# A change to a kernel

A Trainium2 kernel in raw Bass. Each change is traced through the code before it is run; then its result is given, and at the end why.

## The inputs

From the reference program:

~~~python
kernel_name = 'mk_adj_ffn_d1_adj_r2_2bd576'
~~~

The reference program's inputs, by name, type and shape:

~~~text
x: float32 [2048, 256]
adj: float32 [2048, 2048]
L0_gnn_Wq: float32 [256, 2048]
L0_gnn_Wk: float32 [256, 2048]
L0_gnn_Wv: float32 [256, 2048]
L0_gnn_Wout: float32 [2048, 256]
L0_ffn_gate_w: float32 [256, 8]
L0_ffn_gate_b: float32 [8]
L0_ffn_w1: float32 [8, 256, 1024]
L0_ffn_b1: float32 [8, 1024]
L0_ffn_w2: float32 [8, 1024, 256]
L0_ffn_b2: float32 [8, 256]
~~~

## The kernel

This version passes the check below. Parts that the changes do not touch are left out, as marked.

~~~python
from contextlib import ExitStack
import concourse.bass as bass
from concourse import mybir
ALU = mybir.AluOpType
ACT = mybir.ActivationFunctionType
F32 = mybir.dt.float32
F16 = mybir.dt.float16
U32 = mybir.dt.uint32
P = 128
BANK = 512
HALF = 1024
W_SCALE = 64.0
K_SCALE = 0.25
# ... lines 14 to 17 left out
EPS = 1e-5
SCORE_BANKS_FREE = 2
PT_BANKS = 2
PT_SLOTS = 4
BIAS_SLOTS = 2
OUT_BANKS = 2
PROJ_AHEAD = 8
STAGES = 8
def graph_attention_moe(nc, x, adj, wq, wk, wv, wout, gate_w, gate_b, w1, b1, w2, b2, out, bias_dram):
    N, D = x.shape
    H = wq.shape[1] // D
    E, _, F = w1.shape
    TOP = 2
    DC = D // P
# ... lines 32 to 39 stand in the diff
    assert H == 8 and C == H and RB == 256 and DC == 2 and GROUPS == 4 and NT == 16
    with ExitStack() as ctx:
        def sb(name, shape, dt):
            return ctx.enter_context(nc.sbuf_tensor(name, shape, dt))
        def sem(name):
            return ctx.enter_context(nc.semaphore(name))
        xT_hi = sb("xT_hi", [P, DC, RB], F16)
        xT_lo = sb("xT_lo", [P, DC, RB], F16)
# ... lines 48 to 54 left out
        kT_hi, kT_lo = k_mem[:, 0], k_mem[:, 1]
# ... lines 56 to 58 left out
        logits = sb("logits", [P, 2, N], F32)
        bias = sb("bias", [P, 2, N], F32)
        adj_raw = sb("adj_raw", [P, 2, N], F32)
        pT_hi = sb("pT_hi", [P, PT_SLOTS, BANK], F16)
        pT_lo = sb("pT_lo", [P, PT_SLOTS, BANK], F16)
        rows = sb("rows", [P, NT, D], F32)
        out_lo = sb("out_lo", [P, 2, D], F32)
        out_sum = sb("out_sum", [P, D], F32)
        ident = sb("ident", [P, P], F32)
        ones = sb("ones", [P, P], F32)
        x_raw = sb("x_raw", [P, 2, D], F32)
        x_norm = sb("x_norm", [P, 2, D], F32)
        stats = sb("stats", [P, 2, 6], F32)
        mv = sb("mv", [P, 2, 2], F32)
        ln_v = sb("ln_v", [P, 2], F32)
        ln_r = sb("ln_r", [P, 2], F32)
        ln_t = sb("ln_t", [P, 2], F32)
        ln_u = sb("ln_u", [P, 2], F32)
        ln_w = sb("ln_w", [P, 2], F32)
        ln_rstd = sb("ln_rstd", [P, 2], F32)
        minus_half = sb("minus_half", [P, 2], F32)
        x2_sum = sb("x2_sum", [P, D], F32)
# ... lines 81 to 95 left out
        wts_all = sb("wts_all", [P, TOP], F32)
        b1T = sb("b1T", [P, TOP * FC], F32)
        stage_mem = [logits[:].rearrange("p a n -> p (a n)"), bias[:].rearrange("p a n -> p (a n)")]
        stage = [stage_mem[i // 4][:, (i % 4) * HALF:(i % 4 + 1) * HALF] for i in range(STAGES)]
        w_flat = w_parts[:].rearrange("p a b c n -> p (a b c n)")
        EW = TOP * DC * F
        w1_hi, w1_lo = (w_flat[:, i * EW:(i + 1) * EW].rearrange("p (e k f) -> p e k f", e=TOP, k=DC) for i in range(2))
        w2_hi, w2_lo = (w_flat[:, i * EW:(i + 1) * EW].rearrange("p (e j d) -> p e j d", e=TOP, j=FC) for i in (2, 3))
        x2_norm = w_flat[:, 4 * EW:6 * EW].bitcast(F32).rearrange("p (t d) -> p t d", t=NT)
        x2T_hi, x2T_lo = qT_hi, qT_lo
        hid = adj_raw[:, 0, 0:2 * TOK].rearrange("p (b n) -> p b n", b=2)
        b2_rows = adj_raw[0:1, 1, 0:TOP * D].rearrange("p (e d) -> p e d", e=TOP)
        b2_mix = adj_raw[0:1, 1, TOP * D:(TOP + 2) * D].rearrange("p (e d) -> p e d", e=2)
        b1_rows = adj_raw[0:TOP * FC, 1, HALF:HALF + P]
# ... lines 110 to 112 left out
        Y0 = 2
        def bank(b):
            return psum[:, b]
# ... lines 116 to 118 left out
        stage_loaded = [sem(f"stage_loaded{i}") for i in range(STAGES)]
        gate_loaded = sem("gate_loaded")
        consts_made = sem("consts_made")
        ln_steps = sem("ln_steps")
        x_normed = sem("x_normed")
        x2_summed = sem("x2_summed")
        b2_all_ready = sem("b2_all_ready")
        xT_ready = sem("xT_ready")
        xT_hi_ready = sem("xT_hi_ready")
# ... lines 128 to 133 stand in the diff
        scores_ready = sem("scores_ready")
        logits_ready = sem("logits_ready")
        negmax_ready = sem("negmax_ready")
        probs_ready = sem("probs_ready")
# ... lines 138 to 143 left out
        rows_added = sem("rows_added")
# ... lines 145 to 149 left out
        pooled_ready = sem("pooled_ready")
        gate_steps = sem("gate_steps")
        gate_mm = sem("gate_mm")
        gate_exp = sem("gate_exp")
# ... lines 154 to 159 stand in the diff
        b2_ready = sem("b2_ready")
        b2_steps = sem("b2_steps")
        stats_made = sem("stats_made")
        stats_joined = sem("stats_joined")
        b1T_copied = sem("b1T_copied")
        b2_added = sem("b2_added")
        hid_ready = sem("hid_ready")
        gelu_ready = sem("gelu_ready")
# ... lines 168 to 173 stand in the diff
        x_pos = x.rearrange("(s p c) d -> s p c d", s=2, p=P)
        out_pos = out.rearrange("(s p c) d -> s p c d", s=2, p=P)
# ... lines 176 to 215 stand in the diff
            return tile.rearrange("p (c r) -> p c r", c=C)
        def by_column(tile):
# ... lines 218 to 220 left out
        def _(sp):
            def load_rows(h):
                src = x_rows[:, 2 * h:2 * h + 2] if isinstance(h, int) else x_rows[:, bass.ds(2 * h, 2)]
# ... lines 224 to 234 stand in the diff
                sp.dma_start(rows_pos[s], x_pos[s]).then_inc(rows_loaded, 16)
            sp.dma_start(gw[:], gate_w.rearrange("(k p) e -> p k e", p=P)).then_inc(gate_loaded, 16)
            sp.dma_start(gb[:], gate_b.rearrange("(a e) -> a e", a=1)).then_inc(gate_loaded, 16)
            sp.wait_ge(x_normed, 2)
# ... lines 239 to 261 left out
            load_bias(H - 1)
            sp.wait_ge(experts_picked, 1)
            sp.wait_ge(pT_ready, 4 * H * NT)
# ... lines 265 to 285 stand in the diff
            nc.gpsimd.memset(ones[:], 1.0).then_inc(consts_made, 1)
            nc.gpsimd.memset(minus_half[:], -0.5).then_inc(consts_made, 1)
            nc.gpsimd.memset(x2_sum[:], 0.0).then_inc(consts_made, 1)
# ... lines 289 to 325 stand in the diff
        PROJ = 4 * C
        def projected(c, k2, n):
            src = bank(3 * k2 + n if n < 3 else OUT0 + k2).rearrange("p (k n) -> p k n", k=2)
# ... lines 329 to 341 stand in the diff
                    project_out(pair, n)
# ... lines 343 to 348 stand in the diff
        @block.tensor
        def _(pe):
            def three(o, a_hi, a_lo, b_hi, b_lo, first, last):
                nc.tensor.matmul(o, a_hi, b_hi, start=first, stop=False)
                nc.tensor.matmul(o, a_hi, b_lo, start=False, stop=False)
                return nc.tensor.matmul(o, a_lo, b_hi, start=False, stop=last)
            def transpose_rows(b, two_tiles, normed, hold=False):
                pe.wait_ge(x_normed, normed)
                for tt in range(2):
                    for k in range(DC):
                        mm = nc.tensor.transpose(bank(b)[:, k * RB + tt * P:k * RB + tt * P + P],
                                                 two_tiles[:, tt, k * P:(k + 1) * P], ident[:])
                mm.then_inc(xT_ready, 1)
            def project(h, pair, k2):
                base = h * PROJ + pair * 8
# ... lines 364 to 370 stand in the diff
                            cols = bass.ds(c * RB + d * P, P)
                            mm = three(bank(b)[:, d * RB:(d + 1) * RB], w_hi[:, n, k, cols], w_lo[:, n, k, cols],
                                       xT_hi[:, k], xT_lo[:, k], k == 0, k == DC - 1)
# ... lines 374 to 380 stand in the diff
                        mm = three(bank(OUT0 + k2)[:, s * D:(s + 1) * D],
                                   vT_hi[:, k2, d, s * P:(s + 1) * P], vT_lo[:, k2, d, s * P:(s + 1) * P],
                                   wo_hi[:, wr, :], wo_lo[:, wr, :], d == 0, d == DC - 1)
                mm.then_inc(proj_ready, 1)
# ... lines 385 to 394 left out
            def transpose_probs(g, par, group):
                pe.wait_ge(pT_split, group + 1)
                for b in range(4):
                    mm = nc.tensor.transpose(bank(PT0 + g % 2)[:, b * P:(b + 1) * P],
                                             logits[:, par, g * BANK + b * P:g * BANK + (b + 1) * P], ident[:])
                mm.then_inc(pT_ready, 1)
            def weigh(g, par, group):
                pe.wait_ge(pT_split, group + 1 + PT_BANKS)
                for b in range(4):
                    t = 4 * g + b
                    sl = slice(b * P, (b + 1) * P)
                    nc.tensor.matmul(bank(OUT0 + par), pT_hi[:, g, sl], vo[:, t].rearrange("p a d -> p (a d)"),
                                     start=(t == 0), stop=False)
                    mm = nc.tensor.matmul(bank(OUT0 + par)[:, D:2 * D], pT_lo[:, g, sl], vo[:, t, 0],
                                          start=False, stop=(t == NT - 1))
                mm.then_inc(pT_used, 1)
            pe.wait_ge(consts_made, 5)
            transpose_rows(0, x_norm, 2)
            def head(h, last):
                u2, g4, ub = h * (2 * NT), h * (4 * NT), h * NT
                pe.wait_ge(logits_ready, u2 + SCORE_BANKS_FREE)
                pe.wait_ge(pT_split, g4 + PT_BANKS)
                pe.wait_ge(xT_split, h + 1)
                own_wait(pe)
# ... lines 419 to 426 stand in the diff
                pe.wait_ge(proj_split, h * PROJ + PROJ + PROJ_AHEAD)
                pe.wait_ge(probs_ready, ub + 1)
                for g in range(2):
                    transpose_probs(g, 0, g4 + g)
                with pe.Fori(1, NT // 2) as pair:
                    i = 2 * pair
                    for k2 in range(2):
                        for g in range(GROUPS):
# ... lines 435 to 438 left out
                            else:
                                if g == 2:
                                    pe.wait_ge(probs_ready, ub + i + k2)
                                transpose_probs(g - 2, 1 - k2, group + 2)
# ... lines 443 to 521 stand in the diff
                act.wait_ge(xT_ready, ready)
                nc.scalar.activation(dst, bank(b).rearrange("p (k n) -> p k n", k=DC), ACT.Copy).then_inc(xT_hi_ready, 1)
            def copy_proj(base, c, n):
                k2 = n // 4
                act.wait_ge(proj_ready, base + n + 1)
                src, dst, _, scale = projected(c, k2, n % 4)
                nc.scalar.activation(dst, src, ACT.Copy, scale=scale).then_inc(proj_hi_ready, 1)
            def exp_row(par, unit):
                act.wait_ge(negmax_ready, unit + 1 + BIAS_SLOTS)
                nc.scalar.activation(logits[:, par], logits[:, par], ACT.Exp, bias=negmax[:, par:par + 1],
                                     scale=1.0, accum_out=rowsum[:, par:par + 1]).then_inc(probs_ready, 1)
            def copy_pT(g, group):
                act.wait_ge(pT_used, group + 1)
                act.wait_ge(pT_ready, group + 1)
                nc.scalar.activation(pT_hi[:, g], bank(PT0 + g % 2), ACT.Copy).then_inc(pT_hi_ready, 1)
            def copy_out(par, unit, group_end):
                act.wait_ge(pT_used, group_end + PT_SLOTS)
                act.wait_ge(rows_added, unit + 1)
                nc.scalar.activation(out_lo[:, par], bank(OUT0 + par)[:, D:2 * D], ACT.Copy).then_inc(out_lo_ready, 1)
            def split_hi(i):
                _, st, hi, _ = piece(i)
                act.wait_ge(*piece_loaded(i))
# ... lines 544 to 551 stand in the diff
            act.sem_inc(negmax_ready, BIAS_SLOTS)
            act.sem_inc(pT_used, PT_SLOTS)
            act.sem_inc(rows_added, OUT_BANKS)
            act.sem_inc(proj_split, PROJ_AHEAD)
            def head(h, first, last):
# ... lines 557 to 566 left out
                with act.Fori(1, NT // 2) as pair:
                    i = 2 * pair
                    for k2 in range(2):
                        at = g4 + 4 * i + (4 * k2 - 8)
                        copy_pT(2, at + 2)
                        exp_row(1 - k2, ub + i + (k2 - 1))
                        copy_pT(3, at + 3)
# ... lines 574 to 604 stand in the diff
            act.sem_inc(hid_split, 2)
            act.sem_inc(hid_used, 4)
            act.sem_inc(y_added, 4)
            nc.scalar.preload_act_table(ACT.Gelu)
            def gelu(q, n):
                act.wait_ge(hid_ready, q * TOP * FC + n + 1)
                act.wait_ge(hid_split, q * TOP * FC + n + 1)
                nc.scalar.activation(hid[:, n % 2], bank(n % 2), ACT.Gelu, bias=b1T[:, n:n + 1],
                                     scale=1.0 / W_SCALE).then_inc(gelu_ready, 1)
# ... lines 614 to 624 stand in the diff
            with act.Fori(1, NQ) as q:
                for n in range(TOP * FC):
                    gelu(q, n)
        @block.vector
        def _(dve):
# ... lines 630 to 639 stand in the diff
                nc.vector.bn_stats(stats[:, slot], src).then_inc(stats_made, 1)
# ... lines 641 to 655 stand in the diff
                return of[:, t] if isinstance(t, int) else of[:, bass.ds(t, 1)].rearrange("p a d -> p (a d)")
            def split_xT(b, hi, lo, ready):
                dve.wait_ge(xT_hi_ready, ready)
                nc.vector.tensor_tensor(lo, bank(b).rearrange("p (k n) -> p k n", k=DC), hi,
                                        ALU.subtract).then_inc(xT_split, 1)
            def split_proj(base, c, n):
                dve.wait_ge(proj_hi_ready, base + n + 1)
                src, hi, lo, scale = projected(c, n // 4, n % 4)
                nc.vector.scalar_tensor_tensor(lo, src, scale, hi, ALU.mult, ALU.subtract).then_inc(proj_split, 1)
# ... lines 665 to 680 left out
            def split_pT(g, group):
                dve.wait_ge(pT_hi_ready, group + 1)
                nc.vector.tensor_tensor(pT_lo[:, g], bank(PT0 + g % 2), pT_hi[:, g], ALU.subtract).then_inc(pT_split, 1)
# ... lines 684 to 693 left out
            def mask(t, par, stored):
                dve.wait_ge(adj_loaded[par], 8 * (t - par) + 16)
                if stored:
                    dve.wait_ge(bias_stored[par], 8 * (t - par))
                nc.vector.tensor_scalar(by_position(bias[:, par]), by_column(adj_raw[:, par]), 0.0, MASKED,
                                        ALU.is_equal, ALU.mult).then_inc(mask_made, 1)
            def head(h, first, last):
# ... lines 701 to 705 left out
                def finish(t, par):
                    add_rows(par, ub + t, u3 + 3 * t, t)
                    if last:
                        dve.wait_ge(rows_added, ub + t + 1 + OUT_BANKS)
# ... lines 710 to 715 stand in the diff
                        at = g4 + 4 * i + (4 * k2 - 8)
                        bias_half(1, 1 - k2, u2 + 2 * i + (2 * k2 - 2), None)
# ... lines 718 to 723 left out
                        split_pT(3, at + 3)
                        split_pT(0, at + 4)
# ... lines 726 to 735 stand in the diff
                            split_proj(h * PROJ + pair * 8, 2 * pair + n // 4, n)
                bias_half(0, 0, u2, bias_there(0, 0))
                bias_half(1, 0, u2, None)
                if first:
                    mask(2, 0, True)
# ... lines 741 to 748 stand in the diff
                    steps(NT - 2, 1, 0)
                elif last:
                    steps(2, 0, 1)
                    with dve.Fori(2, NT // 2) as pair:
                        steps(2 * pair, 0, 2)
# ... lines 754 to 796 stand in the diff
            nc.vector.max(top_v[:], gate[:]).then_inc(gate_steps, 1)
# ... lines 798 to 822 stand in the diff
                dve.wait_ge(gelu_ready, q * NH + n + 1 + 2)
                nc.vector.tensor_copy(pT_hi[:, n % 4], hid[:, n % 2]).then_inc(hid_hi_ready, 1)
                dve.wait_ge(hid_hi_ready, q * NH + n + 1)
# ... lines 826 to 846 stand in the diff
    import concourse.bacc as bacc
# ... lines 848 to 862 left out
~~~

## The check

Each version is built for the chip and then run in the instruction-level simulator with its race detector on. The run must end, and the outputs must be finite and agree with the reference within bounds. A version can fail by a data race, a semaphore race, a deadlock, NaN or inf, wrong values, a read of memory that it has not written, or a refusal by the build. The simulator fills memory that was never written with NaN and refuses most reads of bytes that still belong to an earlier tile.

## Change 1, to the kernel above

~~~diff
--- before.py
+++ after.py
@@ -32,8 +32,9 @@
     NT = N // P
     C = N // (N // H)
     RB = N // H
-    PAIRS = NT // 2
     FC = F // P
+    EQ = 4
+    NE = 2 * EQ * TOP
     TOK = 512
     NQ = N // TOK
     GROUPS = N // BANK
@@ -128,6 +129,7 @@
         xT_split = sem("xT_split")
         w_hi_ready = sem("w_hi_ready")
         w_split = sem("w_split")
+        wo_split = sem("wo_split")
         proj_ready = sem("proj_ready")
         proj_hi_ready = sem("proj_hi_ready")
         proj_split = sem("proj_split")
@@ -154,6 +156,7 @@
         experts_picked = sem("experts_picked")
         weights_bcast = sem("weights_bcast")
         b_loaded = sem("b_loaded")
+        e_loaded = [sem(f"e_loaded{i}") for i in range(NE)]
         e_hi_ready = sem("e_hi_ready")
         e_split = sem("e_split")
         b1T_ready = sem("b1T_ready")
@@ -168,6 +171,7 @@
         hid_hi_ready = sem("hid_hi_ready")
         hid_split = sem("hid_split")
         hid_used = sem("hid_used")
+        y_ready = sem("y_ready")
         y_added = sem("y_added")
         stored = sem("stored")
         x_rows = x.rearrange("(t p) d -> p t d", p=P)
@@ -176,40 +180,47 @@
         adj_pos = adj.rearrange("(s p c) m -> c s p m", s=2, p=P)
         rows_pos = [rows[:].rearrange("p (c s) d -> p s c d", s=2)[:, s] for s in range(2)]
         PC = 2 * RB
-        pieces = [(wout, 0, DC)]
-        pieces += [(w, b * PC, PC) for b in range(N // PC) for w in (wv, wk, wq)]
+        pieces = [(w, b * PC, PC) for b in range(N // PC) for w in (wk, wv, wq)]
+        pieces.insert(2, (wout, 0, DC))
         pieces += [(wout, j, min(4, H * DC - j)) for j in range(DC, H * DC, 4)]
         NW = len(pieces)
+        NWO = sum(w is wout for w, _, _ in pieces)
+        def stage_of(i):
+            return i if i < STAGES else i % (STAGES // 2)
         def piece(i):
             w, at, n = pieces[i]
             if w is wout:
                 src = wout[at * P:(at + n) * P, :].rearrange("(j p) d -> p j d", p=P)
-                st = stage[i % STAGES][:, 0:n * D].rearrange("p (j d) -> p j d", j=n)
+                st = stage[stage_of(i)][:, 0:n * D].rearrange("p (j d) -> p j d", j=n)
                 return src, st, wo_hi[:, at:at + n], wo_lo[:, at:at + n]
-            m = (i - 1) % 3
+            m = (wk, wv, wq).index(w)
             src = w[:, at:at + n].rearrange("(k p) m -> p k m", p=P)
-            st = stage[i % STAGES].rearrange("p (k m) -> p k m", k=DC)
+            st = stage[stage_of(i)].rearrange("p (k m) -> p k m", k=DC)
             return src, st, w_hi[:, m, :, at:at + n], w_lo[:, m, :, at:at + n]
         def piece_loaded(i):
-            return stage_loaded[i % STAGES], 16 * (i // STAGES + 1)
-        HF = F // 2
-        HJ = FC // 2
-        NE = 4 * TOP
+            return stage_loaded[stage_of(i)], 16 * sum(stage_of(j) == stage_of(i) for j in range(i + 1))
+        def piece_split(i):
+            same = sum((w is wout) == (pieces[i][0] is wout) for w, _, _ in pieces[:i + 1])
+            return (wo_split if pieces[i][0] is wout else w_split), same
+        QF, QJ = F // EQ, FC // EQ
         def expert_piece(i, picked=None):
-            e, half, second = i // 4, i % 4 // 2, i % 2
+            e, quarter, second = i // (2 * EQ), i % (2 * EQ) // 2, i % 2
+            st = stage[i // 2][:, (i % 2) * BANK:(i % 2 + 1) * BANK]
             src = None
             if second:
-                st = stage[i].rearrange("p (j d) -> p j d", j=HJ)
+                st = st.rearrange("p (j d) -> p j d", j=QJ)
                 if picked:
-                    src = w2[bass.ds(picked[e], 1), half * HF:(half + 1) * HF].rearrange("a (j p) d -> p (a j) d", p=P)
-                return src, st, w2_hi[:, e, half * HJ:(half + 1) * HJ], w2_lo[:, e, half * HJ:(half + 1) * HJ]
-            st = stage[i].rearrange("p (k f) -> p k f", k=DC)
-            cols = slice(half * HF, (half + 1) * HF)
+                    rows_of = slice(quarter * QF, (quarter + 1) * QF)
+                    src = w2[bass.ds(picked[e], 1), rows_of].rearrange("a (j p) d -> p (a j) d", p=P)
+                js = slice(quarter * QJ, (quarter + 1) * QJ)
+                return src, st, w2_hi[:, e, js], w2_lo[:, e, js]
+            st = st.rearrange("p (k f) -> p k f", k=DC)
+            cols = slice(quarter * QF, (quarter + 1) * QF)
             if picked:
                 src = w1[bass.ds(picked[e], 1), :, cols].rearrange("a (k p) f -> p (a k) f", p=P)
             return src, st, w1_hi[:, e, :, cols], w1_lo[:, e, :, cols]
-        def expert_loaded(i):
-            return stage_loaded[i], 16 * (len(range(i, NW, STAGES)) + 1)
+        def expert_split(n, second):
+            return 2 * (n // QJ) + 1 + second
         def own_wait(engine):
             engine.sem_inc(waited, 1)
         def by_position(tile):
@@ -224,11 +235,12 @@
                 sp.dma_start(x_raw[:], src).then_inc(x_loaded, 16)
             load_rows(0)
             for i in range(NW):
-                if i >= STAGES:
-                    sp.wait_ge(w_split, i - STAGES + 1)
+                before = [j for j in range(i) if stage_of(j) == stage_of(i)]
+                if before:
+                    sp.wait_ge(*piece_split(before[-1]))
                 src, st, _, _ = piece(i)
                 sp.dma_start(st, src).then_inc(piece_loaded(i)[0], 16)
-                if i == 3:
+                if i == STAGES - 1:
                     for t in range(2):
                         sp.dma_start(adj_raw[:, t], adj_pos[0, t]).then_inc(adj_loaded[t], 16)
             for s in range(2):
@@ -265,21 +277,24 @@
             sp.wait_ge(logits_ready, 2 * H * NT + 2)
             picked = [sp.value_load(top_i[0:1, e:e + 1], min_val=0, max_val=E - 1) for e in range(TOP)]
             for i in range(NE):
-                if i == 2:
+                src, st, _, _ = expert_piece(i, picked)
+                sp.dma_start(st, src).then_inc(e_loaded[i], 16)
+                if i == 0:
                     for e in range(TOP):
                         sp.dma_start(b1_rows[e * FC:(e + 1) * FC, :],
                                      b1[bass.ds(picked[e], 1)].rearrange("a (j p) -> (a j) p", p=P)
                                      ).then_inc(b_loaded, 16)
                         sp.dma_start(b2_rows[:, e], b2[bass.ds(picked[e], 1)]).then_inc(b_loaded, 16)
-                src, st, _, _ = expert_piece(i, picked)
-                sp.dma_start(st, src).then_inc(stage_loaded[i], 16)
-            with sp.Fori(0, NQ) as q:
+            with sp.Fori(0, NQ - 1) as q:
                 sp.wait_ge(y_added, 4 * q + 8)
                 own_wait(sp)
                 for s in range(2):
                     sp.dma_start(out_pos[s, :, bass.ds(2 * q, 2), :], rows_pos[s][:, bass.ds(2 * q, 2), :]
                                  ).then_inc(stored, 16)
-            sp.wait_ge(stored, 32 * NQ)
+            for t in range(NT - 4, NT):
+                sp.wait_ge(y_added, t + 5)
+                sp.dma_start(out_pos[t % 2, :, t // 2, :], rows[:, t]).then_inc(stored, 16)
+            sp.wait_ge(stored, 32 * (NQ - 1) + 64)
         @block.gpsimd
         def _(pool):
             nc.gpsimd.memset(ident[:], 0.0).then_inc(consts_made, 1)
@@ -289,37 +304,30 @@
             pool.wait_ge(consts_made, 4)
             nc.gpsimd.affine_select(out=ident[:], in_=ident[:], compare_op=ALU.not_equal, fill=1.0, base=0,
                                     pattern=[[-1, P]], channel_multiplier=1).then_inc(consts_made, 1)
-            def inverse_std(cols, joined, base):
-                pool.wait_ge(stats_joined, joined)
-                own_wait(pool)
-                nc.gpsimd.tensor_scalar(ln_v[:, cols], mv[:, cols, 1], EPS, None, ALU.add).then_inc(ln_steps, 1)
+            def power(cols, base):
                 pool.wait_ge(ln_steps, base + 1)
                 nc.gpsimd.tensor_tensor(ln_r[:, cols], ln_v[:, cols], minus_half[:, cols], ALU.pow).then_inc(ln_steps, 1)
-                pool.wait_ge(ln_steps, base + 2)
-                nc.gpsimd.tensor_tensor(ln_t[:, cols], ln_r[:, cols], ln_r[:, cols], ALU.mult).then_inc(ln_steps, 1)
-                pool.wait_ge(ln_steps, base + 3)
-                nc.gpsimd.tensor_tensor(ln_u[:, cols], ln_t[:, cols], ln_v[:, cols], ALU.mult).then_inc(ln_steps, 1)
-                pool.wait_ge(ln_steps, base + 4)
-                own_wait(pool)
-                nc.gpsimd.tensor_scalar(ln_w[:, cols], ln_u[:, cols], -0.5, 1.5, ALU.mult, ALU.add).then_inc(ln_steps, 1)
-                pool.wait_ge(ln_steps, base + 5)
-                nc.gpsimd.tensor_tensor(ln_rstd[:, cols], ln_w[:, cols], ln_r[:, cols], ALU.mult).then_inc(ln_steps, 1)
-            inverse_std(slice(0, 2), 2, 0)
+            power(slice(0, 2), 0)
             with pool.Fori(0, NT // 2) as c:
                 for k in range(2):
                     pool.wait_ge(mask_made, 2 * c + k + 1)
                     nc.gpsimd.tensor_tensor(by_position(bias[:, k]), by_position(bias[:, k]),
                                             by_column(adj_raw[:, k]), ALU.add).then_inc(bias_made, 1)
             with pool.Fori(1, H) as h:
-                inverse_std(slice(0, 2), 2 * h + 2, 6 * h)
-            with pool.Fori(0, NT // 2) as pair:
+                power(slice(0, 2), 6 * h)
+            def second_norm(pair, k, added):
+                t = 2 * pair + k
+                power(slice(k, k + 1), 6 * H + 6 * t)
+                if added:
+                    pool.wait_ge(x_normed, 2 * H + 1 + t)
+                    own_wait(pool)
+                    tile = x2_norm[:, t] if isinstance(t, int) else x2_norm[:, bass.ds(t, 1)].rearrange("p a d -> p (a d)")
+                    nc.gpsimd.tensor_tensor(x2_sum[:], x2_sum[:], tile, ALU.add).then_inc(x2_summed, 1)
+            with pool.Fori(0, NT // 2 - 1) as pair:
                 for k in range(2):
-                    inverse_std(slice(k, k + 1), 2 * H + 1 + 2 * pair + k, 6 * H + 12 * pair + 6 * k)
-                    pool.wait_ge(x_normed, 2 * H + 1 + 2 * pair + k)
-                    own_wait(pool)
-                    nc.gpsimd.tensor_tensor(x2_sum[:], x2_sum[:],
-                                            x2_norm[:, bass.ds(2 * pair + k, 1)].rearrange("p a d -> p (a d)"),
-                                            ALU.add).then_inc(x2_summed, 1)
+                    second_norm(pair, k, True)
+            for k in range(2):
+                second_norm(NT // 2 - 1, k, k == 0)
             pool.wait_ge(b2_all_ready, 1)
             for t in range(NT):
                 nc.gpsimd.tensor_tensor(rows[:, t], rows[:, t], b2_all[:], ALU.add).then_inc(b2_added, 1)
@@ -329,13 +337,13 @@
             cols = bass.ds(c * RB, RB)
             t = bass.ds(2 * c, 2)
             if n == 0:
+                return src, kT_hi[:, :, cols], kT_lo[:, :, cols], K_SCALE / W_SCALE
+            if n == 1:
                 return src, vT_hi[:, k2], vT_lo[:, k2], 1.0 / W_SCALE
-            if n == 1:
-                return src, kT_hi[:, :, cols], kT_lo[:, :, cols], K_SCALE / W_SCALE
             if n == 2:
                 return src, qT_hi[:, :, cols], qT_lo[:, :, cols], Q_SCALE / W_SCALE
             return src, vo[:, t, 0], vo[:, t, 1], 1.0 / W_SCALE
-        def interleaved(split, project_out):
+        def interleaved(split, project_out, after_pair=None):
             i = 4
             for pair in range(C // 2):
                 for n in range(8):
@@ -343,6 +351,8 @@
                     if n % 2 == 1 and i < min(NW, 4 + 3 * (pair + 1) + (n // 2 if pair == 3 else 0)):
                         split(i)
                         i += 1
+                if after_pair:
+                    after_pair(pair)
             while i < NW:
                 split(i)
                 i += 1
@@ -364,7 +374,7 @@
                 c = 2 * pair + k2
                 for n in range(3):
                     b = 3 * k2 + n
-                    pe.wait_ge(w_split, 3 * pair + n + 2)
+                    pe.wait_ge(w_split, 3 * pair + n + 1)
                     pe.wait_ge(proj_split, base + 4 * k2 + n + 1)
                     for d in range(DC):
                         for k in range(DC):
@@ -374,7 +384,8 @@
                     mm.then_inc(proj_ready, 1)
                 pe.wait_ge(rows_added, h * NT + OUT_BANKS)
                 pe.wait_ge(proj_split, base + 4 * k2 + 4)
-                pe.wait_ge(proj_split, base + 4 * k2 + 1 + PROJ_AHEAD)
+                pe.wait_ge(proj_split, base + 4 * k2 + 2 + PROJ_AHEAD)
+                pe.wait_ge(wo_split, 1)
                 for s in range(2):
                     for d in range(DC):
                         wr = bass.ds(h * DC + d, 1)
@@ -419,8 +430,7 @@
                 with pe.Fori(0, C // 2) as pair:
                     for k2 in range(2):
                         project(h, pair, k2)
-                pe.wait_ge(w_split, NW)
-                pe.wait_ge(proj_split, h * PROJ + PROJ - 1 + PROJ_AHEAD)
+                pe.wait_ge(proj_split, h * PROJ + PROJ - 3 + PROJ_AHEAD)
                 for s in range(2):
                     for g in range(GROUPS):
                         scores(g, u2 + 2 * s, s)
@@ -443,79 +453,106 @@
                             if g == 0:
                                 pe.wait_ge(rows_added, ub + i + (k2 - 1))
                             weigh(g, k2, group)
-                for k2 in range(2):
-                    for g in range(GROUPS):
-                        group = g4 + 4 * (NT - 2 + k2) + g
-                        if g < 2:
-                            transpose_probs(g + 2, k2, group + 2)
-                        elif k2 == 0:
-                            if g == 2:
-                                pe.wait_ge(probs_ready, ub + NT)
-                            transpose_probs(g - 2, 1, group + 2)
-                        if g == 0:
-                            pe.wait_ge(rows_added, ub + NT - 2 + k2 + 1)
-                        weigh(g, k2, group)
-                        if k2 == 1 and g == 0 and not last:
-                            pe.wait_ge(logits_ready, u2 + 2 * NT + SCORE_BANKS_FREE)
-                            transpose_rows(0, x_norm, 2 * h + 4)
-            with pe.Fori(0, H - 1) as h:
-                head(h, False)
-            head(H - 1, True)
+                at = g4 + 4 * (NT - 2)
+                transpose_probs(2, 0, at + 2)
+                transpose_probs(3, 0, at + 3)
+                pe.wait_ge(rows_added, ub + NT - 1)
+                for g in range(3):
+                    weigh(g, 0, at + g)
+                pe.wait_ge(probs_ready, ub + NT)
+                transpose_probs(0, 1, at + 4)
+                weigh(3, 0, at + 3)
+                transpose_probs(1, 1, at + 5)
+                pe.wait_ge(rows_added, ub + NT)
+                weigh(0, 1, at + 4)
+                pe.wait_ge(logits_ready, u2 + 2 * NT + SCORE_BANKS_FREE)
+                if last:
+                    x2_group(0)
+                else:
+                    transpose_rows(0, x_norm, 2 * h + 4)
+                transpose_probs(2, 1, at + 6)
+                weigh(1, 1, at + 5)
+                if last:
+                    x2_group(1)
+                transpose_probs(3, 1, at + 7)
+                weigh(2, 1, at + 6)
+                if last:
+                    x2_group(2)
+                    x2_group(3)
+                else:
+                    pe.wait_ge(wo_split, NWO)
+                weigh(3, 1, at + 7)
             def x2_group(g):
                 if g >= 6:
                     pe.wait_ge(xT_split, H + g - 5)
                 transpose_rows(g % 6, x2_norm[:, 2 * g:2 * g + 2], 2 * H + 2 * g + 2)
-            pe.wait_ge(logits_ready, 2 * H * NT + SCORE_BANKS_FREE)
+            with pe.Fori(0, H - 1) as h:
+                head(h, False)
+            head(H - 1, True)
             pe.wait_ge(pT_split, 4 * H * NT + PT_BANKS)
-            for g in range(7):
+            for g in range(4, 7):
                 x2_group(g)
+            pe.wait_ge(rows_added, H * NT + OUT_BANKS - 1)
+            pe.wait_ge(x2_summed, NT - 1)
+            pe.wait_ge(x_normed, 2 * H + NT)
+            for k in range(DC):
+                cols = slice(k * P, (k + 1) * P)
+                nc.tensor.matmul(bank(6)[:, k:k + 1], x2_sum[:, cols], ones[:, 0:1], start=True, stop=False)
+                mm = nc.tensor.matmul(bank(6)[:, k:k + 1], x2_norm[:, NT - 1, cols], ones[:, 0:1], start=False, stop=True)
+            mm.then_inc(pooled_ready, 1)
             pe.wait_ge(rows_added, H * NT + OUT_BANKS)
-            pe.wait_ge(x2_summed, NT)
-            for k in range(DC):
-                mm = nc.tensor.matmul(bank(6)[:, k:k + 1], x2_sum[:, k * P:(k + 1) * P], ones[:, 0:1],
-                                      start=True, stop=True)
-            mm.then_inc(pooled_ready, 1)
-            x2_group(7)
+            pe.wait_ge(gate_loaded, 32)
             pe.wait_ge(gate_steps, 1)
-            pe.wait_ge(gate_loaded, 32)
             for k in range(DC):
                 mm = nc.tensor.matmul(bank(7)[0:1, 0:E], pooledT[:, k:k + 1], gw[:, k],
                                       start=(k == 0), stop=(k == DC - 1))
             mm.then_inc(gate_mm, 1)
+            x2_group(7)
             pe.wait_ge(gate_steps, 7)
             nc.tensor.matmul(bank(6)[:, 8:8 + TOP], ones[0:1, :], wts[:], start=True, stop=True).then_inc(gate_mm, 1)
-            pe.wait_ge(b_loaded, 64)
-            nc.tensor.transpose(bank(7)[:, 16:16 + TOP * FC], b1_rows, ident[0:TOP * FC, 0:TOP * FC]).then_inc(b1T_ready, 1)
-            pe.wait_ge(weights_bcast, 1)
-            pe.wait_ge(b2_steps, 2)
-            nc.tensor.matmul(bank(6)[:, D:2 * D], ones[0:1, :], b2_mix[:, 1], start=True, stop=True).then_inc(b2_ready, 1)
             NH = TOP * FC
             def hidden(q, n):
                 e, j = divmod(n, FC)
                 tok = bass.ds(q * TOK, TOK)
-                pe.wait_ge(e_split, 4 * e + 2 * (j // HJ) + 1)
+                pe.wait_ge(e_split, expert_split(n, False))
+                pe.wait_ge(gelu_ready, q * NH + n + 1)
                 for k in range(DC):
                     mm = three(bank(n % 2), w1_hi[:, e, k, j * P:(j + 1) * P], w1_lo[:, e, k, j * P:(j + 1) * P],
                                x2T_hi[:, k, tok], x2T_lo[:, k, tok], k == 0, k == DC - 1)
                 mm.then_inc(hid_ready, 1)
+            def outputs(q, m):
+                e, j = divmod(m, FC)
+                pe.wait_ge(hid_split, q * NH + m + 1 + 2)
+                pe.wait_ge(e_split, expert_split(m, True))
+                for t in range(4):
+                    if m == 0:
+                        pe.wait_ge(y_added, q * 4 + t + 1)
+                    mm = three(bank(Y0 + t)[:, 0:D], pT_hi[:, m % 4, t * P:(t + 1) * P],
+                               pT_lo[:, m % 4, t * P:(t + 1) * P],
+                               w2_hi[:, e, j], w2_lo[:, e, j], m == 0, m == NH - 1)
+                    if m == NH - 1 and t < 3:
+                        mm.then_inc(y_ready, 1)
+                mm.then_inc(hid_used, 1)
+            def quarter(q, first, last):
+                for n in range(1, NH + 1):
+                    if n < NH:
+                        hidden(q, n)
+                    elif not last:
+                        hidden(q + 1, 0)
+                    if first and n == 1:
+                        pe.wait_ge(weights_bcast, 1)
+                        pe.wait_ge(b2_steps, 2)
+                        nc.tensor.matmul(bank(6)[:, D:2 * D], ones[0:1, :], b2_mix[:, 1],
+                                         start=True, stop=True).then_inc(b2_ready, 1)
+                    outputs(q, n - 1)
             pe.wait_ge(xT_split, 2 * H)
-            with pe.Fori(0, NQ) as q:
-                for n in range(NH + 1):
-                    if n < NH:
-                        pe.wait_ge(gelu_ready, q * NH + n + 1)
-                        hidden(q, n)
-                    if n >= 1:
-                        m = n - 1
-                        e, j = divmod(m, FC)
-                        if m == 0:
-                            pe.wait_ge(y_added, q * 4 + 4)
-                        pe.wait_ge(hid_split, q * NH + m + 1 + 2)
-                        pe.wait_ge(e_split, 4 * e + 2 * (j // HJ) + 2)
-                        for t in range(4):
-                            mm = three(bank(Y0 + t)[:, 0:D], pT_hi[:, m % 4, t * P:(t + 1) * P],
-                                       pT_lo[:, m % 4, t * P:(t + 1) * P],
-                                       w2_hi[:, e, j], w2_lo[:, e, j], m == 0, m == NH - 1)
-                        mm.then_inc(hid_used, 1)
+            hidden(0, 0)
+            pe.wait_ge(b_loaded, 64)
+            nc.tensor.transpose(bank(7)[:, 16:16 + TOP * FC], b1_rows, ident[0:TOP * FC, 0:TOP * FC]).then_inc(b1T_ready, 1)
+            quarter(0, True, False)
+            with pe.Fori(1, NQ - 1) as q:
+                quarter(q, False, False)
+            quarter(NQ - 1, False, True)
         @block.scalar
         def _(act):
             def copy_xT(b, dst, ready):
@@ -544,8 +581,8 @@
                 nc.scalar.activation(hi, st, ACT.Copy, scale=W_SCALE).then_inc(w_hi_ready, 1)
             def expert_hi(i):
                 _, st, hi, _ = expert_piece(i)
-                act.wait_ge(*expert_loaded(i))
-                scale = wts_all[:, i // 4:i // 4 + 1] if i % 2 else W_SCALE
+                act.wait_ge(e_loaded[i], 16)
+                scale = wts_all[:, i // (2 * EQ):i // (2 * EQ) + 1] if i % 2 else W_SCALE
                 nc.scalar.activation(hi, st, ACT.Copy, scale=scale).then_inc(e_hi_ready, 1)
             act.sem_inc(logits_ready, SCORE_BANKS_FREE)
             act.sem_inc(pT_split, PT_BANKS)
@@ -574,31 +611,39 @@
                         copy_pT(0, at + 4)
                         copy_pT(1, at + 5)
                         copy_out(k2, ub + i + (k2 - 2), at + 4)
-                for k2 in range(2):
-                    at = g4 + 4 * (NT - 2 + k2)
-                    copy_pT(2, at + 2)
-                    if k2 == 0:
-                        exp_row(1, ub + NT - 1)
-                    elif not last:
-                        copy_xT(0, xT_hi[:], h + 2)
-                    copy_pT(3, at + 3)
-                    if k2 == 0:
-                        copy_pT(0, at + 4)
-                        copy_pT(1, at + 5)
-                    copy_out(k2, ub + NT - 2 + k2, at + 4)
+                at = g4 + 4 * (NT - 2)
+                copy_pT(2, at + 2)
+                copy_pT(3, at + 3)
+                exp_row(1, ub + NT - 1)
+                copy_pT(0, at + 4)
+                copy_pT(1, at + 5)
+                copy_out(0, ub + NT - 2, at + 4)
+                if last:
+                    copy_x2T(0)
+                else:
+                    copy_xT(0, xT_hi[:], h + 2)
+                copy_pT(2, at + 6)
+                if last:
+                    copy_x2T(1)
+                copy_pT(3, at + 7)
+                if last:
+                    copy_x2T(2)
+                    copy_x2T(3)
+                copy_out(1, ub + NT - 1, at + 8)
+            def copy_x2T(g):
+                copy_xT(g % 6, x2T_hi[:, :, g * RB:(g + 1) * RB], H + g + 1)
             nc.scalar.preload_act_table(ACT.Exp)
             split_hi(0)
-            split_hi(1)
             copy_xT(0, xT_hi[:], 1)
-            split_hi(2)
-            split_hi(3)
+            for i in range(1, 4):
+                split_hi(i)
             head(0, True, False)
             nc.scalar.preload_act_table(ACT.Exp)
             with act.Fori(1, H - 1) as h:
                 head(h, False, False)
             head(H - 1, False, True)
-            for g in range(8):
-                copy_xT(g % 6, x2T_hi[:, :, g * RB:(g + 1) * RB], H + g + 1)
+            for g in range(4, 8):
+                copy_x2T(g)
             act.wait_ge(gate_steps, 4)
             nc.scalar.activation(gdiff[:, 1:2], gdiff[:, 0:1], ACT.Exp).then_inc(gate_exp, 1)
             act.sem_inc(gelu_ready, 2)
@@ -614,11 +659,12 @@
             expert_hi(0)
             act.wait_ge(weights_bcast, 1)
             expert_hi(1)
+            expert_hi(2)
             act.wait_ge(b1T_copied, 1)
             for n in range(TOP * FC):
                 gelu(0, n)
-                if n % 2 == 0 and n // 2 + 2 < NE:
-                    expert_hi(n // 2 + 2)
+                if n + 3 < NE:
+                    expert_hi(n + 3)
                 if n == 2:
                     act.wait_ge(b2_ready, 1)
                     nc.scalar.activation(b2_all[:], bank(6)[:, D:2 * D], ACT.Copy).then_inc(b2_all_ready, 1)
@@ -630,10 +676,10 @@
             def split_lo(i):
                 _, st, hi, lo = piece(i)
                 dve.wait_ge(w_hi_ready, i + 1)
-                nc.vector.scalar_tensor_tensor(lo, st, W_SCALE, hi, ALU.mult, ALU.subtract).then_inc(w_split, 1)
+                nc.vector.scalar_tensor_tensor(lo, st, W_SCALE, hi, ALU.mult, ALU.subtract).then_inc(piece_split(i)[0], 1)
             def expert_lo(i):
                 _, st, hi, lo = expert_piece(i)
-                scale = wts_all[:, i // 4:i // 4 + 1] if i % 2 else W_SCALE
+                scale = wts_all[:, i // (2 * EQ):i // (2 * EQ) + 1] if i % 2 else W_SCALE
                 dve.wait_ge(e_hi_ready, i + 1)
                 nc.vector.scalar_tensor_tensor(lo, st, scale, hi, ALU.mult, ALU.subtract).then_inc(e_split, 1)
             def row_stats(src, slot, made):
@@ -641,15 +687,28 @@
                 dve.wait_ge(stats_made, made)
                 own_wait(dve)
                 nc.vector.bn_aggr(mv[:, slot], stats[:, slot]).then_inc(stats_joined, 1)
+            def inverse_std(cols, joined, base):
+                dve.wait_ge(stats_joined, joined)
+                own_wait(dve)
+                nc.vector.tensor_scalar(ln_v[:, cols], mv[:, cols, 1], EPS, None, ALU.add).then_inc(ln_steps, 1)
+                dve.wait_ge(ln_steps, base + 2)
+                nc.vector.tensor_tensor(ln_t[:, cols], ln_r[:, cols], ln_r[:, cols], ALU.mult).then_inc(ln_steps, 1)
+                dve.wait_ge(ln_steps, base + 3)
+                nc.vector.tensor_tensor(ln_u[:, cols], ln_t[:, cols], ln_v[:, cols], ALU.mult).then_inc(ln_steps, 1)
+                dve.wait_ge(ln_steps, base + 4)
+                nc.vector.tensor_scalar(ln_w[:, cols], ln_u[:, cols], -0.5, 1.5, ALU.mult, ALU.add).then_inc(ln_steps, 1)
+                dve.wait_ge(ln_steps, base + 5)
+                nc.vector.tensor_tensor(ln_rstd[:, cols], ln_w[:, cols], ln_r[:, cols], ALU.mult).then_inc(ln_steps, 1)
             def normalise(dst, src, slot, steps):
                 dve.wait_ge(ln_steps, steps)
                 nc.vector.tensor_scalar(dst, src, mv[:, slot, 0:1], ln_rstd[:, slot:slot + 1],
                                         ALU.subtract, ALU.mult).then_inc(x_normed, 1)
-            def head_stats(h):
+            def head_rows(h):
                 dve.wait_ge(x_loaded, 16 * h + 16)
+                own_wait(dve)
                 for t in range(2):
                     row_stats(x_raw[:, t], t, 2 * h + t + 1)
-            def head_rows(h):
+                inverse_std(slice(0, 2), 2 * h + 2, 6 * h)
                 for t in range(2):
                     normalise(x_norm[:, t], x_raw[:, t], t, 6 * h + 6)
             def one_tile(of, t):
@@ -710,6 +769,7 @@
                         own_wait(dve)
                         row_stats(one_tile(rows, t), par, 2 * H + t + 1)
                 def second_norm(t, par):
+                    inverse_std(slice(par, par + 1), 2 * H + t + 1, 6 * H + 6 * t)
                     normalise(one_tile(x2_norm, t), one_tile(rows, t), par, 6 * H + 6 * t + 6)
                 def steps(i, masks, normed):
                     for k2 in range(2):
@@ -726,10 +786,14 @@
                         split_pT(1, at + 5)
                         finish(i + (k2 - 2), k2)
                 if first:
-                    interleaved(split_lo, lambda pair, n: split_proj(8 * pair, 2 * pair + n // 4, n))
-                    dve.wait_ge(w_split, NW)
-                    for t in range(2):
-                        mask(t, t, False)
+                    def first_masks(pair):
+                        if pair in (1, 2):
+                            if pair == 1:
+                                dve.wait_ge(w_split, STAGES - 1)
+                            mask(pair - 1, pair - 1, False)
+                    interleaved(split_lo, lambda pair, n: split_proj(8 * pair, 2 * pair + n // 4, n), first_masks)
+                    dve.wait_ge(w_split, NW - NWO)
+                    dve.wait_ge(wo_split, NWO)
                 else:
                     with dve.Fori(0, C // 2) as pair:
                         for n in range(8):
@@ -741,8 +805,6 @@
                 bias_half(0, 1, u2 + 2, bias_there(1, 1))
                 for g in range(2):
                     split_pT(g, g4 + g)
-                if not last:
-                    head_stats(h + 1)
                 if first:
                     with dve.Fori(1, NT // 2 - 1) as pair:
                         steps(2 * pair, 2, 0)
@@ -754,43 +816,47 @@
                 else:
                     with dve.Fori(1, NT // 2) as pair:
                         steps(2 * pair, 0, 0)
-                for k2 in range(2):
-                    at = g4 + 4 * (NT - 2 + k2)
-                    if k2 == 0:
-                        bias_half(1, 1, u2 + 2 * NT - 2, None)
-                        if not last:
-                            head_rows(h + 1)
-                    split_pT(2, at + 2)
-                    if last:
-                        second_norm(NT - 3 + k2, 1 - k2)
-                    elif k2 == 1:
-                        split_xT(0, xT_hi[:], xT_lo[:], h + 2)
-                    split_pT(3, at + 3)
-                    if k2 == 0:
-                        split_pT(0, at + 4)
-                        split_pT(1, at + 5)
-                    finish(NT - 2 + k2, k2)
+                at = g4 + 4 * (NT - 2)
+                bias_half(1, 1, u2 + 2 * NT - 2, None)
+                split_pT(2, at + 2)
+                split_pT(3, at + 3)
+                if last:
+                    second_norm(NT - 3, 1)
+                else:
+                    head_rows(h + 1)
+                split_pT(0, at + 4)
+                split_pT(1, at + 5)
+                finish(NT - 2, 0)
+                if last:
+                    split_x2T(0)
+                else:
+                    split_xT(0, xT_hi[:], xT_lo[:], h + 2)
+                split_pT(2, at + 6)
+                if last:
+                    second_norm(NT - 2, 0)
+                    split_x2T(1)
+                split_pT(3, at + 7)
+                if last:
+                    split_x2T(2)
+                    split_x2T(3)
+                finish(NT - 1, 1)
                 if last:
                     second_norm(NT - 1, 1)
-            head_stats(0)
+            def split_x2T(g):
+                cols = slice(g * RB, (g + 1) * RB)
+                split_xT(g % 6, x2T_hi[:, :, cols], x2T_lo[:, :, cols], H + g + 1)
+            head_rows(0)
             split_lo(0)
-            split_lo(1)
-            head_rows(0)
             split_xT(0, xT_hi[:], xT_lo[:], 1)
-            split_lo(2)
-            split_lo(3)
+            for i in range(1, 4):
+                split_lo(i)
             head(0, True, False)
             with dve.Fori(1, H - 1) as h:
                 head(h, False, False)
             head(H - 1, False, True)
-            def split_x2T(g):
-                cols = slice(g * RB, (g + 1) * RB)
-                split_xT(g % 6, x2T_hi[:, :, cols], x2T_lo[:, :, cols], H + g + 1)
-            for g in range(6):
-                split_x2T(g)
+            split_x2T(4)
             dve.wait_ge(pooled_ready, 1)
             nc.vector.tensor_scalar(pooledT[:], bank(6)[:, 0:DC], 1.0 / N, None, ALU.mult).then_inc(gate_steps, 1)
-            split_x2T(6)
             dve.wait_ge(gate_mm, 1)
             nc.vector.tensor_tensor(gate[:], bank(7)[0:1, 0:E], gb[:], ALU.add).then_inc(gate_steps, 1)
             dve.wait_ge(gate_steps, 2)
@@ -798,25 +864,28 @@
             dve.wait_ge(gate_steps, 3)
             nc.vector.max_index(top_i[:], top_v[:], gate[:]).then_inc(experts_picked, 1)
             nc.vector.tensor_tensor(gdiff[:, 0:1], top_v[:, 1:2], top_v[:, 0:1], ALU.subtract).then_inc(gate_steps, 1)
-            split_x2T(7)
+            split_x2T(5)
             dve.wait_ge(gate_exp, 1)
             nc.vector.tensor_scalar(gdiff[:, 2:3], gdiff[:, 1:2], 1.0, None, ALU.add).then_inc(gate_steps, 1)
             dve.wait_ge(gate_steps, 5)
             nc.vector.reciprocal(wts[:, 0:1], gdiff[:, 2:3]).then_inc(gate_steps, 1)
             dve.wait_ge(gate_steps, 6)
             nc.vector.tensor_tensor(wts[:, 1:2], gdiff[:, 1:2], wts[:, 0:1], ALU.mult).then_inc(gate_steps, 1)
+            split_x2T(6)
+            split_x2T(7)
             dve.wait_ge(gate_mm, 2)
             nc.vector.tensor_scalar(wts_all[:], bank(6)[:, 8:8 + TOP], W_SCALE, None, ALU.mult).then_inc(weights_bcast, 1)
-            dve.wait_ge(weights_bcast, 1)
             expert_lo(0)
-            expert_lo(1)
             dve.wait_ge(b1T_ready, 1)
             nc.vector.tensor_copy(b1T[:], bank(7)[:, 16:16 + TOP * FC]).then_inc(b1T_copied, 1)
             dve.wait_ge(b_loaded, 64)
             nc.vector.tensor_scalar(b2_mix[:, 0], b2_rows[:, 0], wts[:, 0:1], None, ALU.mult).then_inc(b2_steps, 1)
+            dve.wait_ge(weights_bcast, 1)
+            expert_lo(1)
             dve.wait_ge(b2_steps, 1)
             nc.vector.scalar_tensor_tensor(b2_mix[:, 1], b2_rows[:, 1], wts[:, 1:2], b2_mix[:, 0],
                                            ALU.mult, ALU.add).then_inc(b2_steps, 1)
+            expert_lo(2)
             NH = TOP * FC
             def split_hidden(q, n):
                 dve.wait_ge(hid_used, q * NH + n + 1)
@@ -826,21 +895,29 @@
                 nc.vector.tensor_tensor(pT_lo[:, n % 4], hid[:, n % 2], pT_hi[:, n % 4],
                                         ALU.subtract).then_inc(hid_split, 1)
             def add_experts(q):
-                dve.wait_ge(hid_used, q * NH + NH + 4)
                 for t in range(4):
+                    if t < 3:
+                        dve.wait_ge(y_ready, 3 * q + t + 1)
+                    else:
+                        dve.wait_ge(hid_used, q * NH + NH + 4)
                     dve.wait_ge(b2_added, 4 * q + t + 1)
                     tile = one_tile(rows, 4 * q + t)
                     nc.vector.scalar_tensor_tensor(tile, bank(Y0 + t)[:, 0:D], 1.0 / W_SCALE, tile,
                                                    ALU.mult, ALU.add).then_inc(y_added, 1)
             for n in range(NH):
                 split_hidden(0, n)
-                if n % 2 == 0 and n // 2 + 2 < NE:
-                    expert_lo(n // 2 + 2)
+                if n + 3 < NE:
+                    expert_lo(n + 3)
+            split_hidden(1, 0)
             add_experts(0)
-            with dve.Fori(1, NQ) as q:
-                for n in range(NH):
+            with dve.Fori(1, NQ - 1) as q:
+                for n in range(1, NH):
                     split_hidden(q, n)
+                split_hidden(q + 1, 0)
                 add_experts(q)
+            for n in range(1, NH):
+                split_hidden(NQ - 1, n)
+            add_experts(NQ - 1)
 _NAMES = ["x", "adj", "L0_gnn_Wq", "L0_gnn_Wk", "L0_gnn_Wv", "L0_gnn_Wout", "L0_ffn_gate_w", "L0_ffn_gate_b",
           "L0_ffn_w1", "L0_ffn_b1", "L0_ffn_w2", "L0_ffn_b2"]
 def kernel(**inputs):
~~~

### Trace

**Step 1, the hunks in order.**
- Constants: `PAIRS` goes; `EQ = 4` and `NE = 16` arrive.
- Semaphores: `wo_split`, `e_loaded[16]` and `y_ready` are new.
- Pieces: order becomes k, v, q with wout at index 2; `stage_of`, `piece_split`, quarter-size expert pieces and `expert_split` are new.
- SP: waits use `piece_split`, adj loads move to i == 7, experts load on `e_loaded`, and the last four tiles are stored singly.
- Pool: keeps only `power`; the sum skips tile 15.
- `projected`: n = 0 is k and n = 1 is v. `interleaved` gains `after_pair`.
- PE: new `w_split`/`proj_split`/`wo_split` waits, an unrolled head tail with `x2_group(0..3)`, a two-matmul pooled sum, and a rotated expert loop.
- ACT and DVE: matching tails, `inverse_std` on DVE, early masks, a rotated expert loop, and `y_ready` waits.

**Step 2, weight pieces.** N = 2048 and PC = 512 give 12 k/v/q pieces. The order is k0, v0, wout0, q0, k1, v1, q1, k2, ..., then four wout pieces: NW = 17, NWO = 5. Stages run 0..7, then i % 4. Stage 0 holds pieces 0, 8, 12, 16, and its load counts are 16, 32, 48, 64. Piece 10 reuses stage 2, and `before[-1]` is piece 2, so SP waits for `wo_split` 1. Each reload follows the DVE split, which itself follows the ACT read through `w_hi_ready`. This reuse is ordered.

**Step 3, projection order.** `w_split, 3 * pair + n + 1` at pair 0 needs 3, met by pieces 0, 1, 3 in the prologue. Pair 1 needs 6 (through piece 6, split during pair 0). Pair 2 needs 9 (through piece 9, split during pair 1). Pair 3 needs 12 (through piece 12, split during pair 2). The index `m` in `w_hi` and `projected` agree on k, v, q. The value projection reads vT from split index base+4k2+1, whose count with the preset 8 is base+4k2+2+8, as written.

**Step 4, is the weaker wait before scores enough?** `h * PROJ + PROJ - 3 + PROJ_AHEAD` is 37 for h = 0, so 29 splits are done, through index 28, the last k in bank 3. Banks 0, 1, 2 were freed at indices 24, 25, 26. The last q (index 30, chunk 7) may be pending. The body of `scores` is left out. The layout `adj_pos[c, s]` with tile t = 2c+s makes units 0 and 1 use chunk 0 of q. Banks 4 and 5 are next written by probability transposes, after the full `PROJ + PROJ_AHEAD` wait.

**Step 5, masks into staging memory.** `bias[:, 0]` overlies stages 4 and 5, and `bias[:, 1]` overlies 6 and 7. These hold only pieces 4..7. Among pieces 0..7 seven are not wout, so `w_split` 7 covers piece 7, split early in pair 1, before the mask. Logits are written after `w_split, NW - NWO` and `wo_split, NWO`. Could head 1 read an unsplit wout piece? PE waits `wo_split, NWO` at every non-last tail.

**Step 6, the norm chain.** Steps base+1 (DVE), +2 (Pool), +3..+6 (DVE) each wait for the step before. The next base+1 follows `normalise`, which waits +6, so `ln_steps` has no alternative order. Heads end at 6H and tile t starts at 6H+6t. Pool for tile 14 first needs tile 13 normalised, which DVE does at the tail's `second_norm(NT - 3, 1)`. Same-engine RAW has semaphores: `stats_made`, `stats_joined`, `ln_steps`.

**Step 7, head tail, let at = group of unit 14.** With preset 2, T(at+2) needs splits through at, and T(at+3) through at+1. `rows_added, ub + NT - 1` means tile 12 is added, freeing OUT0; `ub + NT` frees OUT0+1. PE then weighs at..at+2, transposes at+4, weighs at+3, transposes at+5, weighs at+4.
- DVE by then has split at+2..at+5, in order. `finish(14)` needs `copy_out`, which needs `pT_used` through at+3; that weigh precedes every x2 group.
- ACT takes x2T(0), at+6, x2T(1), at+7, x2T(2), x2T(3). PE produces them in the same order, and weigh(at+6) before group 2 needs only split at+6, which DVE does before `split_x2T(2)`.

No cycle appears. In non-last heads `head_rows` comes before split at+4, with Pool free to answer.

**Step 8, x2 banks and qT.** Groups 0..3 use banks 0..3 after `logits_ready, u2 + 2 * NT + SCORE_BANKS_FREE`, so all scores have been read, and qT is free as well since those matmuls finished. Groups 4 and 5 wait for `pT_split, 4 * H * NT + PT_BANKS`. Group 6 waits `xT_split` H+1 for bank 0, and group 7 waits H+2 for bank 1.

The closures `x2_group`, `copy_x2T` and `split_x2T` are defined before `head` is called.

**Step 9, pooled sum and gate.** Pool adds tiles 0..14, so `x2_summed` reaches 15 = NT-1. Tile 15 enters by the second matmul after `x_normed, 2 * H + NT`. By the Trainium skill's PSUM page, a start matmul clears bits across the whole bank. Column 0's group is already complete when column 1 starts, so nothing is lost. Bank 6 is free at `H * NT + OUT_BANKS - 1`; bank 7 waits for the full count. PE issues group 7 before `gate_steps` 7, so ACT's copies 4..7 and then Exp can run.

**Step 10, experts.** Old 1024-column halves give F = 1024, so QF = 256, QJ = 2 and each piece is 512 columns: sixteen half-stages. `expert_split(n)` is 2(n//2)+1 or +2: n = 0 gives 1/2, n = 9 gives 9/10, n = 15 gives 15/16. DVE has split pieces through n+2 before hidden n, so hidden n (piece at most n) and its output (at most n+1) can proceed. `hidden(0, 0)` needs only `expert_lo(0)`, placed before the `b1T_ready` wait. Bank 0 is free after `xT_split, 2 * H`. `b2_steps` needs `b_loaded` 64, made by four DMAs.

**Step 11, rotated loop.** `hidden(1, 0)` needs `gelu_ready` 17 = preset 2 + 15, so gelu 14 has left bank 0. `split_hidden(1, 0)` needs `hid_used` 17 = preset 4 + 13 outputs, releasing slot 0. PE's output 15 waits for split 15, done earlier on DVE. Is bank 2 read while written? `y_ready` 3q+1 follows its last matmul, and the next quarter writes it only after `y_added` 4q+5 for the old q. Banks 3..5 follow the same rule, bank 5 using `hid_used`. DVE and PE both cover q = 0, 1..2, 3.

**Step 12, stores.** SP's q = 0..2 waits 8, 12, 16. Tiles 12..15 wait 17..20 and use s = t%2, c = t//2, matching `rows_pos`. The total is 96 + 64 = 160. The new semaphores number 18.

**Step 13, forecast.** No fault was found. The riskiest access is the first scores beside unfinished last projections; it is closed by the 37 count with banks 4 and 5 kept for the later full wait, though the `scores` body is unseen. A pass is the expected result.

Verdict before the run: it passes the check (chance of passing: 85 in 100).

### Result

The version passed the check.

## Why change 1 passed

A near version failed with a data race:

~~~text
RaceCondition: Single-core race (core 0)
WRITE(logits) without proper synchronization with prior op READ(logits) which is DVE instruction #63, but this WRITE is only synchronized with DVE instructions through #59.
Prior Instruction I-4542 : DVE TensorScalarPtr wait:S[w_hi_ready]>=17 out=[dt.float16@wo_lo_set+3584:[[4096, 128], [1, 512]]] in=[dt.float32@logits_set:[[4096, 128], [1, 512]], 64, dt.float16@wo_hi_set+3584:[[4096, 128], [1, 512]]] op0=AluOpType.mult reverse0=False op1=AluOpType.subtract reverse1=False apply_transpose=False is_tensor_scalar_addr=False is_scalar_tensor_tensor=True is_tensor_tensor_scan=False negate_second_output=False  update:S[wo_split]++1
[cut]
~~~

From that version to this one:

~~~diff
--- before.py
+++ after.py
@@ -793,4 +793,6 @@
                             mask(pair - 1, pair - 1, False)
                     interleaved(split_lo, lambda pair, n: split_proj(8 * pair, 2 * pair + n // 4, n), first_masks)
+                    dve.wait_ge(w_split, NW - NWO)
+                    dve.wait_ge(wo_split, NWO)
                 else:
                     with dve.Fori(0, C // 2) as pair:
~~~

The place most easily broken is the hand-over of staging memory to `logits`. `stage_mem` puts stages 0 to 3 in `logits`, and piece 16, the last wout piece, lands in stage 0. Its `split_lo` reads that memory on DVE, waits `w_hi_ready` 17 and now increments `wo_split`, not `w_split`.

The near version lacked the two waits after `interleaved`. Its message names exactly this read: `wait:S[w_hi_ready]>=17`, `logits_set` as input, `wo_lo_set+3584` (row block 14 times 256) as output, `update:S[wo_split]++1`. The new WRITE(logits) was synchronised only through DVE #59, while the read is #63. The message cuts off the writer; it is likely the first `bias_half`, whose body is left out.

`dve.wait_ge(w_split, NW - NWO)` covers the 12 k/v/q splits and `dve.wait_ge(wo_split, NWO)` the 5 wout splits, piece 16 among them. The old kernel had one `dve.wait_ge(w_split, NW)` there, and PE also waited `w_split, NW` before the scores; this change removed both. The rule that the checker wants a semaphore between the DVE read and the later write comes from the message. What a chip would do without the waits is not run.

The trace in hindsight. The forecast was right. Step 5 decided it: it quotes both waits as what puts the logits writes after the staging reads. Step 13 ranked the scores wait riskier.

Step 7, "DVE by then has split at+2..at+5": `weigh(0, 1, at + 4)` forces splits only through at+4.

Step 10, "DVE has split pieces through n+2 before hidden n": that holds before `split_hidden(0, n)`; `hidden(0, 0)` waits only for `e_split` 1. Neither slip opens a race.

Step 4 leaned on the left-out `scores` body and bank constants. The pass settles in the simulator its doubt about scores beside the last projections.

To carry over. When a change splits one semaphore into two and moves or drops the wait on the old total, check that every write into memory aliased with the staging buffers still waits for all the splits that read that memory, on whichever of the two semaphores they count, even when reader and writer may share an engine.
